# A change to a kernel

A Trainium2 kernel in raw Bass. Each change is traced through the code before it is run; then its result is given, and at the end why.

## The inputs

From the reference program:

~~~python
kernel_name = 'mk_gnn_resnorm_d4_gnn_r16_a76f2f'
~~~

The reference program's inputs, by name, type and shape:

~~~text
x: float32 [6250, 256]
src: int32 [100000]
dst: int32 [100000]
edge_attr_128: float32 [100000, 128]
edge_weight: float32 [100000]
L0_gnn_W: float32 [256, 256]
L0_gnn_b: float32 [256]
L1_gnn_W1: float32 [256, 256]
L1_gnn_b1: float32 [256]
L1_gnn_W2: float32 [256, 256]
L1_gnn_b2: float32 [256]
L1_gnn_eps: float32 []
L1_gnn_gamma: float32 [256]
L1_gnn_beta: float32 [256]
L2_gnn_eps: float32 [1]
L2_gnn_W1: float32 [256, 256]
L2_gnn_b1: float32 [256]
L2_gnn_g1: float32 [256]
L2_gnn_be1: float32 [256]
L2_gnn_W2: float32 [256, 256]
L2_gnn_b2: float32 [256]
L2_gnn_g2: float32 [256]
L2_gnn_be2: float32 [256]
L3_gnn_w_W: float32 [256, 256]
L3_gnn_w_b: float32 [256]
L3_gnn_ew_W: float32 [128, 256]
L3_gnn_ew_b: float32 [256]
L3_gnn_a_W: float32 [768, 1]
L3_gnn_a_b: float32 [1]
~~~

## The kernel

This version passes the check below. Parts that the changes do not touch are left out, as marked.

~~~python
from contextlib import ExitStack
import concourse.bass as bass
from concourse import mybir
P = 128
ALU = mybir.AluOpType
ACT = mybir.ActivationFunctionType
F32 = mybir.dt.float32
I32 = mybir.dt.int32
BF16 = mybir.dt.bfloat16
U8 = mybir.dt.uint8
AX_X = mybir.AxisListType.X
N_NODES = 6250
# ... lines 13 to 24 left out
G = 8
RG = 4
R = G * RG
BIN = 16
FULL = BIN * P
SLOTS = T * BIN
SUMS = SLOTS + T
GROUPS = SLOTS // G
ROUNDS = (T - 1) // 2
PADS = T * FULL - N_EDGES
MOST_SLOTS = (N_EDGES + T * (P - 1)) // P
ITERS = -(-MOST_SLOTS // R)
# ... lines 37 to 47 left out
RING_USES = [-(-GROUPS // RG), -(-GROUPS // RG), GROUPS // RG, GROUPS // RG, 0]
assert PADS >= 0 and CH <= P and CH % BIN == 0 and GROUPS % RG == 2 and 2 * G == BIN and R == 2 * BIN
# ... lines 50 to 66 left out
NJ = -(-T // 2)
# ... lines 68 to 73 left out
def wait(eng, sem, n):
    if not isinstance(n, int) or n > 0:
        eng.wait_ge(sem, n)
# ... lines 77 to 111 left out
def quarters(r):
    return range(2, RG) if isinstance(r, int) and r < 0 else range(RG)
def group_of(r, k):
    return r * RG + (k + 2)
def bin_of(r, k):
    return r * 2 + (1 + k // 2)
def sums_until(layer, r, k):
    return r * (2 * BIN + 2) + (layer * SUMS + (BIN + 1) * (1 + k // 2) + (k % 2) * (G + 1))
# ... lines 120 to 126 left out
def ring_group_3(b, u, k):
    return b, u * RG + k
# ... lines 129 to 131 left out
def gnn_program(nc, a, out):
    with ExitStack() as ctx:
# ... lines 134 to 143 left out
        tile_src = sb("tile_src", [P, SUMS + 1], I32)
        tile_dst = sb("tile_dst", [P, SUMS + 1], I32)
# ... lines 146 to 156 left out
        ident = sb("ident", [P, P])
        iota = sb("iota", [P, P])
        ones = sb("ones", [P, P])
        before = sb("before", [P, P])
# ... lines 161 to 248 left out
        bin_tile = [tile[:, 0:SUMS].rearrange("p (b i) -> p b i", i=BIN + 1) for tile in (tile_src, tile_dst)]
        table_at = [flat_dst[:, 400:400 + SUMS], z1[:, 128:128 + SUMS]]
# ... lines 251 to 258 left out
        ps = ctx.enter_context(nc.psum_tensor("ps", [P, 8, 512], F32))
# ... lines 260 to 263 left out
        def y_pair(j, i):
            bank = 6 if isinstance(j, int) and j >= NJ - 2 else 5
            return ps[:, bank, i * D:(i + 1) * D]
# ... lines 267 to 277 left out
        names = """units_known pads_set list_ready list_in list_psum listed cross_ready lanes_ready chain_psum
# ... lines 279 to 285 left out
          idx_token sel_ready summed added eps_ready
# ... lines 287 to 290 left out
        sem = {n: ctx.enter_context(nc.semaphore(n)) for n in names.split()}
# ... lines 292 to 310 left out
        def ring_filled(layer, r, k):
            n = (2 + k) % RG
            return gathered[n], r * (16 * G) + 16 * G * (layer * RING_USES[n] + 1 + (2 + k) // RG)
        def ring_slots_3(e):
            return slice(e % RG3 * G, (e % RG3 + 1) * G)
        def ring_filled_3(b, e):
            n = e % RG3
            return gathered[n], b * (RG * 16 * G) + 16 * G * (3 * RING_USES[n] + e // RG3 + 1)
# ... lines 319 to 347 left out
        def _(sp):
# ... lines 349 to 356 left out
            sp.dma_start(bc[:, 0, :], a["L0_gnn_b"].rearrange("(a d) -> a d", a=1).to_broadcast([P, D])).then_inc(sem["weights_in"], 16)
            sp.dma_start(ewW[:, :], a["L3_gnn_ew_W"]).then_inc(sem["weights_in"], 16)
            aw = a["L3_gnn_a_W"].rearrange("n o -> (n o)")
            sp.dma_start(bc[:, 1, :], aw[2 * D:3 * D].rearrange("(a d) -> a d", a=1).to_broadcast([P, D])).then_inc(sem["weights_in"], 16)
            sp.dma_start(bc[:, 2, :], a["L3_gnn_ew_b"].rearrange("(a d) -> a d", a=1).to_broadcast([P, D])).then_inc(sem["weights_in"], 16)
# ... lines 362 to 365 left out
            with nc.allow_non_contiguous_dma(reason="a few hundred words, once"):
# ... lines 367 to 370 left out
                for c, v in ((EPS1, a["L1_gnn_eps"]), (EPS2, a["L2_gnn_eps"]), (AB, a["L3_gnn_a_b"])):
                    sp.dma_start(col[:, c:c + 1], v.rearrange("(a d) -> a d", a=1).to_broadcast([P, 1])).then_inc(sem["cols_in"], 16)
# ... lines 373 to 394 left out
            def load_weights(w1, w2, vectors):
# ... lines 396 to 398 left out
                for j, v in enumerate(vectors):
                    sp.dma_start(bc[:, j, :], v.rearrange("(a d) -> a d", a=1).to_broadcast([P, D])).then_inc(sem["weights_in"], 16)
# ... lines 401 to 435 left out
        def _(pool):
            pool.memset(ones[:, :], 1.0).then_inc(sem["consts"], 1)
            pool.memset(ident[:, :], 0.0).then_inc(sem["consts"], 1)
# ... lines 439 to 446 left out
            pool.affine_select(out=ident[:, :], in_=ident[:, :], compare_op=ALU.not_equal, fill=1.0, base=0,
# ... lines 448 to 494 left out
            def fetch_list_3():
# ... lines 496 to 500 left out
                for c in range(UC):
# ... lines 502 to 504 left out
                    pool.tensor_tensor(keys, keys, unit_tile[0:n, c:c + 1].to_broadcast([n, P]), ALU.subtract).then_inc(sem["lanes_ready"], 1)
            def gather(layer):
# ... lines 507 to 509 left out
                wait(pool, sem["summed"], layer * SUMS)
                rows, groups = (ring_3, RG3) if layer == 3 else (ring, RG)
                depth = groups * G
                for s in range(SLOTS3 if layer == 3 else SLOTS):
# ... lines 514 to 517 left out
                    if s >= depth:
                        used = s - depth
                        pool.wait_ge(sem["summed"], layer * SUMS + (used + 1 if layer == 3 else used + used // BIN + 2))
# ... lines 521 to 543 left out
        def _(act):
# ... lines 545 to 579 left out
            def edge_round(i, last=False):
                for u in range(ES):
                    if not (last and u == ES - 1):
# ... lines 583 to 587 left out
            edge_round(SITERS - 1, last=True)
# ... lines 589 to 598 left out
            def normalize_job(n, layer, which):
                def body(j):
# ... lines 601 to 609 left out
                    nc.scalar.activation(pair(ACC, j), ones[:, 0:1].to_broadcast([P, in_job(j) * D]), ACT.Copy,
# ... lines 611 to 655 left out
            def weigh(r, k):
                g, q = group_of(r, k), k % 2
                wait(act, sem["one_ready"], g + 1)
                wait(act, sem["summed"], sums_until(2, r, k - 1))
# ... lines 660 to 742 left out
            def exponentials(g, q):
                wait(act, sem["bias_ready"], g + 1)
                wait(act, sem["run_done"], g - 1)
                wait(act, sem["added"], g * G + (3 * SUMS - G))
# ... lines 747 to 751 left out
            def copy_probs(g, q):
                wait(act, sem["p_psum"], g + 1)
                wait(act, sem["summed"], g * G + (3 * SUMS - G))
# ... lines 755 to 771 left out
            def attend_round(i, b, u):
                last = isinstance(i, int) and i == ITERS - 1
                inside = not isinstance(i, int) or i >= JOB_LAG
                for k in range(RG):
                    g = i * RG + k
                    if not last or k + 1 < RG:
                        exponentials(g + 1, (k + 1) % 2)
                    if not last or k + 1 < RG:
                        copy_probs(g + 1, (k + 1) % 2)
                    if not last or k + 3 < RG:
# ... lines 782 to 802 left out
        def _(pe):
# ... lines 804 to 810 left out
            def order_tiles(n):
# ... lines 812 to 815 left out
                nc.tensor.transpose(ps[0:T, 7, 200:200 + P], row_key, ident[:, :]).then_inc(sem["endT_psum"], 1)
# ... lines 817 to 824 left out
                nc.tensor.matmul(ps[:, 7, 400:400 + T], cols[0:T, 31:32].to_broadcast([T, P]), of_place, start=True, stop=True)
                nc.tensor.matmul(ps[:, 7, 340:340 + T], cols[0:T, 3:4].to_broadcast([T, P]), of_place, start=True,
# ... lines 827 to 835 left out
                for bank, at, val in ((6, 400, bins[0:T, 1:2]), (6, 450, cols[0:T, 17:18]), (7, 400, bins[0:T, 7:8])):
                    nc.tensor.matmul(ps[:, bank, at:at + T], val.to_broadcast([T, P]), ident[0:T, 0:T], start=True, stop=True)
# ... lines 838 to 847 left out
            def turn_list(n):
                for c in (UC, *range(UC)):
                    pe.wait_ge(fetched[c], 16 * (n + 1))
                    m = T if c == UC else CH
                    bank, at = list_home(n, c)
                    for f in range((4, 2)[n]):
                        mm = nc.tensor.transpose(ps[:, bank, at + f * m:at + (f + 1) * m], unit_rows[n][0:m, c, :, f], ident[0:m, 0:m])
                    mm.then_inc(sem["list_psum"], 1)
            def turn(phase, view):
                def body(b, q, nt):
                    wait(pe, sem["xT_sbuf"], b * 2 + (XS[phase] - 2))
                    src = tiles(view, b, nt)
                    for k in range(KC):
                        for j in range(nt):
                            mm = nc.tensor.transpose(ps[:, 2 * q + k, j * P:(j + 1) * P],
                                                     src[:, j, k * P:(k + 1) * P], ident[:, :])
# ... lines 864 to 884 left out
            for k in range(KC):
                for m in range(KC):
                    mm = nc.tensor.transpose(ps[:, 6, k * D + m * P:k * D + (m + 1) * P],
                                             W[:, m, k * P:(k + 1) * P], ident[:, :])
            mm.then_inc(sem["wT_psum"], 1)
            pe.wait_ge(sem["wT_ready"], 1)
            pe.wait_ge(sem["x_head"], 16)
            pe.wait_ge(sem["zeroed"], 5)
            pe.wait_ge(sem["split_ready"], 2)
            def first_rows(b, q, nt):
                if b * SB == HEAD_TILES:
                    pe.wait_ge(sem["x_in"], 32)
                turn(0, X)(b, q, nt)
                wait(pe, sem["xT_sbuf"], b * 2 + 2)
                rows_out(b, nt, lambda k, j: xT[:, q, k, j * P:(j + 1) * P], KC, 4, YB[0], bias16[:, 0, :])
                if b == 3:
                    counts(0)
            each_batch(first_rows)
            pe.wait_ge(sem["cols_in"], 16 * 12)
            for m in range(KC):
                mm = nc.tensor.transpose(ps[:, 6, m * P:(m + 1) * P], ewW[:, m * P:(m + 1) * P], ident[:, :])
            mm.then_inc(sem["ew_psum"], 1)
            pe.wait_ge(sem["lin_ready"], 2)
            for m in range(KC):
                nc.tensor.matmul(ps[:, 6, D:D + P], lin[:, m:m + 1].to_broadcast([P, P]), ewT[:, m * P:(m + 1) * P],
                                 start=(m == 0), stop=(m == KC - 1))
            for m in range(KC):
                mm = nc.tensor.matmul(ps[:, 6, D + P:D + P + 1], col[:, EWB + m:EWB + m + 1].to_broadcast([P, P]),
                                      lin[:, m:m + 1], start=(m == 0), stop=(m == KC - 1))
            mm.then_inc(sem["ew_psum"], 1)
            pe.wait_ge(sem["y_used"], NB)
            def turn_attr(i, u):
                q, n = u % 2, i * ES + u
                wait(pe, attr_in[u % AR], i * (32 * ES // AR) + 32 * (u // AR + 1))
                wait(pe, sem["attrT_sbuf"], n - 1)
                for j in range(EC):
                    mm = nc.tensor.transpose(ps[:, q, j * P:(j + 1) * P], attr[:, u % AR, j, :], ident[:, :])
                mm.then_inc(sem["attrT_psum"], 1)
            def edge_z(i, u):
                q, n = u % 2, i * ES + u
                wait(pe, sem["attrT_sbuf"], n + 1)
                wait(pe, sem["pay_ready"], n - 1)
                for j in range(EC):
                    o = ps[:, 2 + 2 * q + j // 2, (j % 2) * D:(j % 2 + 1) * D]
                    nc.tensor.matmul(o, ones16[:, :], bias16[:, 1, :], start=True, stop=False)
                    mm = nc.tensor.matmul(o, attrT[:, u % 4, j * P:(j + 1) * P], ewW[:, :], start=False, stop=True)
                mm.then_inc(sem["ez_psum"], 1)
            def edge_round(i, last=False):
                for u in range(ES):
                    if not (last and u == ES - 1):
                        turn_attr(i, u + 1)
                    edge_z(i, u)
            turn_attr(0, 0)
            edge_round(0)
            with pe.Fori(1, SITERS - 1) as i:
                edge_round(i)
            edge_round(SITERS - 1, last=True)
            order_tiles(0)
            order_slots_3()
            counts(1)
            order_tiles(1)
            pe.wait_ge(sem["tables_ready"], 2)
            pe.wait_ge(sem["pay_ready"], ESTEPS)
            pe.wait_ge(sem["attrT_sbuf"], ESTEPS)
            turn_list(0)
            def slot_sums(layer, r, k):
                g, n = group_of(r, k), sums_until(layer, r, k)
                first = 1 if k % 2 == 0 else 0
                wait(pe, *ring_filled(layer, r, k))
                wait(pe, sem["sel_ready"], g + (layer * GROUPS + 1))
                if first:
                    wait(pe, sem["cross_ready"], bin_of(r, k) + (layer * T + 1))
                    wait(pe, sem["added"], n - BIN)
                    nc.tensor.matmul(cross_sum, sel_x[:, :], ring[:, (2 + k) % RG * G, 0:D], start=True,
                                     stop=True).then_inc(sem["summed"], 1)
                for j in range(G):
                    if j % 2 == 0:
                        wait(pe, sem["added"], n + j - (G - 2))
                    nc.tensor.matmul(slot_sum(j), sel[:, k % 2, j, :], ring[:, (2 + k) % RG * G + j, 0:D],
                                     start=True, stop=True).then_inc(sem["summed"], 1)
            def slot_sums_3(g, q, b, e):
                wait(pe, *ring_filled_3(b, e))
                wait(pe, sem["sel_ready"], g + (3 * GROUPS + 1))
                for j in range(G):
                    n = g * G + (3 * SUMS + j)
                    if j % 2 == 0:
# ... lines 971 to 979 stand in the diff
                sums_round(r)
            pe.wait_ge(sem["added"], SUMS)
            turn_list(1)
            def turn_pair(layer, j):
                wait(pe, sem["job_in"], JB[layer] + j + 1)
                pe.wait_ge(sem["xT_sbuf"], XS[layer] + j)
                for k in range(KC):
                    for i in range(in_job(j)):
                        mm = nc.tensor.transpose(ps[:, 4, k * D + i * P:k * D + (i + 1) * P],
                                                 acc3[:, 2 * j + i, k * P:(k + 1) * P], ident[:, :])
                mm.then_inc(sem["xT_psum"], 1)
            def columns_pair(layer, j):
                n = in_job(j) * P
                pe.wait_ge(sem["xT_sbuf"], XS[layer] + j + 1)
                wait(pe, sem["z_sbuf"], 2 * (ZB[layer] + j))
                if layer == 1:
                    wait(pe, sem["y_used"], YB[1] + min(j, NJ - 2))
                for m in range(KC):
                    for k in range(KC):
                        mm = nc.tensor.matmul(ps[:, 5, m * D:m * D + n], W[:, k, m * P:(m + 1) * P],
                                              job_xT[layer][:, k * D:k * D + n], start=(k == 0), stop=(k == KC - 1))
                mm.then_inc(sem["z_psum"], 1)
            def rows_pair(j):
                pe.wait_ge(sem["z_sbuf"], 2 * (ZB[1] + j + 1))
                if j >= NJ - 1:
                    pe.wait_ge(sem["y_used"], YB[1] + j)
                for i in range(in_job(j)):
                    o = y_pair(j, i)
                    nc.tensor.matmul(o, ones16[:, :], bias16[:, 0, :], start=True, stop=False)
                    for k in range(KC):
                        mm = nc.tensor.matmul(o, job_z[:, k * D + i * P:k * D + (i + 1) * P], W[:, KC + k, :], start=False,
                                              stop=(k == KC - 1))
                mm.then_inc(sem["y_psum"], 1)
            for r in range(-1, ROUNDS):
                for k in quarters(r):
                    slot_sums(1, r, k)
                    j = r - 1
                    if j == 0 and k == 1:
                        pe.wait_ge(sem["weights_in"], WEIGHTS[1])
                        pe.wait_ge(sem["bias_split"], 1)
                    if j >= 0 and k == 1:
                        turn_pair(1, j)
                    if j >= 0 and k == 2:
# ... lines 1023 to 1028 stand in the diff
            rows_pair(NJ - 2)
            columns_pair(1, NJ - 1)
            rows_pair(NJ - 1)
            for r in range(-1, ROUNDS):
                for k in quarters(r):
                    slot_sums(2, r, k)
                    j = r - 1
                    if j == 0 and k == 1:
                        pe.wait_ge(sem["weights_in"], WEIGHTS[2])
                    if j >= 0 and k == 1:
# ... lines 1039 to 1044 stand in the diff
            def turn_list_3(c):
                n = min(P, SLOTS3 - c * P)
                pe.wait_ge(sem["lanes_ready"], c + 1)
                for i, f in enumerate((0, 1, 3)):
                    mm = nc.tensor.transpose(list_3(c, i), rows_3[c][0:n, :, f], ident[0:n, 0:n])
                mm.then_inc(sem["list_psum"], 1)
            pe.wait_ge(sem["added"], 3 * SUMS)
            for c in range(UC - 1):
                turn_list_3(c)
            def slot_tiles_3():
                pe.wait_ge(sem["past_ready"], 1)
                h = SLOTS3 // 2
                nc.tensor.matmul(ps[:, 2, 0:h], ones[0:T, :], past_3[:, 0:h], start=True, stop=True)
                nc.tensor.matmul(ps[:, 3, 0:h], ones[0:T, :], past_3[:, h:], start=True, stop=True).then_inc(sem["past_psum"], 1)
            def lin2b(b, q, nt):
                if b == 4:
                    pe.wait_ge(sem["listed"], 2 * UC + 1)
                    turn_list_3(UC - 1)
                if b == 1:
                    pe.wait_ge(sem["listed"], 2 * UC + 6)
                if b == 8:
                    slot_tiles_3()
                pe.wait_ge(sem["bn_applied"], (b + 1) * KC)
                columns_out(b, q, nt, lambda k: ztf[:, k, nodes(b, nt * P)], KC, ZB["2b"])
            each_batch(lin2b)
            def turn_back(b, q, nt):
                pe.wait_ge(sem["bn_applied"], (NB + b + 1) * KC)
                wait(pe, sem["back_used"], b - 1)
                for j in range(nt):
                    for k in range(KC):
                        c = (j % 2) * D + k * P
                        src = ztf[:, k, nodes(b, nt * P)][:, j * P:(j + 1) * P]
                        mm = nc.tensor.transpose(ps[:, 2 * q + j // 2, c:c + P], src, ident[:, :])
                mm.then_inc(sem["back_psum"], 1)
            each_batch(turn_back)
            pe.wait_ge(sem["back_used"], NB)
            pe.wait_ge(sem["weights_in"], WEIGHTS[3])
            def node_rows(b, q, nt):
                wait(pe, sem["rows_done"], b + (ROWS[2] + 1))
                turn(3, acc3)(b, q, nt)
                wait(pe, sem["xT_sbuf"], b * 2 + (XS[3] + 2))
                rows_out(b, nt, lambda k, j: xT[:, q, k, j * P:(j + 1) * P], 0, 4, YB[3])
            each_batch(node_rows)
            pe.wait_ge(sem["s1_ready"], 1)
            nc.tensor.transpose(ps[0:T, 6, 0:P], s1[:, :], ident[:, :]).then_inc(sem["c_psum"], 1)
            pe.wait_ge(sem["c_ready"], 1)
            h = SLOTS3 // 2
            for j in range(2):
                nc.tensor.matmul(ps[:, 4 + j, 0:h], before[0:T, :], reset[0:T, j * h:(j + 1) * h], start=True,
                                 stop=True).then_inc(sem["c_psum"], 1)
            pe.wait_ge(sem["c_ready"], 4)
            def turn_logits(g, q):
                wait(pe, sem["mask_logit"], g + 1)
                wait(pe, sem["sel_ready"], g + (3 * GROUPS - 1))
                for j in range(G):
                    mm = nc.tensor.transpose(att_bank(q)[:, j * P:(j + 1) * P], logit[:, j, :], ident[:, :])
                mm.then_inc(sem["t_psum"], 1)
            def turn_probs(g, q):
                wait(pe, sem["probT_ready"], (g + 1) * G)
                for j in range(G):
                    mm = nc.tensor.transpose(att_bank(q)[:, j * P:(j + 1) * P], probT[:, j, :], ident[:, :])
                mm.then_inc(sem["p_psum"], 1)
            turn_logits(0, 0)
            turn_logits(1, 1)
            turn_probs(0, 0)
            slot_sums_3(0, 0, 0, 0)
            turn_logits(2, 0)
            def attend_round(i, b, u):
                last = isinstance(i, int) and i == ITERS - 1
                for k in range(RG):
# ... lines 1115 to 1123 stand in the diff
            chain = {"dve_chain": 0, "branch_chain": 0}
            linked = ["dve_chain"]
            def link(ins):
                n = linked[0]
                chain[n] += 1
                ins.then_inc(sem[n], 1)
                dve.wait_ge(sem[n], chain[n])
            v = nc.vector
            link(v.memset(X[:, T - 1, :], 0.0))
            v.memset(key[0][96:P, :], NO_NODE).then_inc(sem["zeroed"], 1)
            v.memset(key[1][96:P, :], NO_NODE).then_inc(sem["zeroed"], 1)
            v.memset(run[0][96:P, :], 0.0).then_inc(sem["zeroed"], 1)
            v.memset(attr[96:P, :, :, :], 0.0).then_inc(sem["zeroed"], 1)
            v.memset(next_key[:, :], NO_NODE).then_inc(sem["zeroed"], 1)
            for rec in (meta_src, meta_dst):
                link(v.memset(rec[:, 0:5, :], 0.0))
                v.memset(rec[:, 0:5, 1], NO_EDGE).then_inc(sem["pads_set"], 1)
            dve.wait_ge(sem["keys_in"], KEYS_IN)
            dve.wait_ge(sem["consts"], 5)
            link(v.tensor_copy(pay_src[:, :, 2], run[0]))
            link(v.tensor_copy(pay_src[:, :, 0], key[1]))
            link(v.tensor_copy(pay_src[:, :, 1], key[0]))
            def tile_counts(n, which):
                link(v.tensor_scalar(ibuf, key[which], 7, None, ALU.arith_shift_right))
                link(v.tensor_copy(bucket, ibuf))
                if n == 1:
                    link(v.tensor_tensor(run[0][:, 0:COLS - 1], bucket[:, 1:], bucket[:, 0:COLS - 1], ALU.is_lt))
                    link(v.tensor_scalar(next_key[:, :], next_key[:, :], 7, None, ALU.arith_shift_right))
                    link(v.tensor_copy(unordered[:, 0:1], next_key[:, :]))
                    link(v.tensor_tensor(run[0][:, COLS - 1:], unordered[:, 0:1], bucket[:, COLS - 1:], ALU.is_lt))
                    link(v.tensor_reduce(unordered[:, 1:2], run[0], AX_X, ALU.add))
                with dve.Fori(0, T) as b:
                    v.tensor_scalar(mask[:, bass.ds(b, 1), :].rearrange("p o c -> p (o c)"), bucket,
                                    iota[:, bass.ds(b, 1)], None, ALU.is_equal, ALU.add,
                                    accum_out=small[:, which, bass.ds(b, 1)]).then_inc(sem["counted"], 1)
                dve.wait_ge(sem["prefix"], n + 1)
                link(v.tensor_copy(small[:, 5, :], ps[:, 7, 0:T]))
                if n == 1:
                    v.tensor_scalar(seen[:, :], ps[:, 7, 120:121], 1.0, None, ALU.min).then_inc(sem["order_known"], 1)
                    dve.wait_ge(sem["order_known"], 1)
                v.tensor_copy(small[:, 2, :], ps[:, 7, 64:64 + T]).then_inc(sem["prefix_out"], 1)
                dve.wait_ge(sem["prefix_out"], n + 1)
            def cut(into, x, add=0.0):
                link(v.tensor_scalar(small[:, 3, :].bitcast(I32), x, add, None, ALU.add))
                link(v.tensor_scalar(small[:, 3, :].bitcast(I32), small[:, 3, :].bitcast(I32), 7, None, ALU.arith_shift_right))
                link(v.tensor_copy(into, small[:, 3, :].bitcast(I32)))
            def bases():
                link(v.tensor_tensor_scan(row_starts, ones[:, 0:T], small[:, 2, :], 0.0, ALU.mult, ALU.add))
                link(v.tensor_tensor(row_starts, row_starts, small[:, 2, :], ALU.subtract))
                link(v.scalar_tensor_tensor(small[:, 5, :], small[:, 5, :], float(FRONT - 1), row_starts, ALU.add, ALU.add))
            def spare_rows():
                link(v.tensor_scalar(mv[:, 1, 5:6], lane_no[:, :], float(COLS), float(LIST - EP * COLS), ALU.mult, ALU.add))
                link(v.tensor_scalar(pos, slot_no[:, 0:COLS], mv[:, 1, 5:6], None, ALU.add))
            def order_rows(n):
                end = slice(T - 1, T)
                cut(row_units, small[:, 2, :], float(P - 1))
                link(v.tensor_scalar(row_units, row_units, 1.0, None, ALU.max))
                link(v.tensor_copy(row_whole, small[:, 2, :]))
                link(v.tensor_scalar(row_whole[:, end], row_whole[:, end], float(PADS), None, ALU.add))
                link(v.tensor_scalar(row_from, row_whole, -float(FULL), 0.0, ALU.add, ALU.max))
                link(v.tensor_scalar(row_need, row_whole, -1.0, float(FULL), ALU.mult, ALU.add))
                link(v.tensor_scalar(row_need, row_need, 0.0, None, ALU.max))
                for total, part in ((row_filled, row_from), (row_line, row_need)):
                    link(v.tensor_tensor_scan(total, ones[:, 0:T], part, part[:, end], ALU.mult, ALU.add))
                    link(v.tensor_copy(total[:, end], part[:, end]))
                link(v.tensor_tensor(row_from, row_filled, row_from, ALU.subtract))
                link(v.tensor_scalar(row_flag, row_whole, float(FULL), None, ALU.is_le))
                link(v.tensor_tensor(row_line, row_line, row_need, ALU.subtract))
                link(v.tensor_tensor(row_line, row_line, row_filled, ALU.subtract))
                link(v.tensor_tensor(row_line, row_line, row_flag, ALU.mult))
                link(v.tensor_tensor(row_line, row_line, row_filled, ALU.add))
                link(v.scalar_tensor_tensor(row_key, row_line, 128.0, iota[:, 0:T], ALU.mult, ALU.add))
                link(v.tensor_scalar(row_key[:, end], row_key[:, end], -float(T), None, ALU.add))
                v.scalar_tensor_tensor(row_key, row_flag, 64.0, row_key, ALU.mult, ALU.add).then_inc(sem["ends_ready"], 1)
                dve.wait_ge(sem["ends_ready"], n + 1)
            def col_of(i, n=1):
                return cols[0:T, i:i + n]
            ONE, NEED, UNITS, ID, SUPPLY, STARTS, WHOLE, FLAG, FILLED, LINE, FROM, KEY = range(12)
            ORDER, NEEDED, BEGIN, GIVER, GIVEN, A, B = range(12, 19)
            PLACE, GIVER_PLACE, OWN, OWN_AT, GIVER_AT, OWN_FIRST, GIVER_FIRST, MIXED, ID2, GIVER2, BEGIN3, END3, AT3, ID3 = range(20, 34)
            def order_tiles(n):
# ... lines 1205 to 1286 left out
                link(v.tensor_copy(table_at[n][:, SLOTS:SUMS], ps[:, 6, 450:450 + T]))
# ... lines 1288 to 1328 left out
            def take_list(n):
# ... lines 1330 to 1333 left out
                link(v.tensor_tensor(given[:, 1, :], given[:, 1, :], table_at[n][:, SLOTS:SUMS], ALU.subtract))
                for c in range(UC):
                    dve.wait_ge(sem["list_psum"], n * (UC + 1) + c + 2)
                    bank, at = list_home(n, c)
                    found = ps[:, bank, at:at + fields * CH].rearrange("p (f s) -> p f s", f=fields)
# ... lines 1339 to 1366 left out
            def rank_block(which, block, c0, c1):
                base = (which * (len(BLOCKS) - 1) + block) * T
                for b in range(T):
# ... lines 1370 to 1372 left out
                    v.tensor_tensor_scan(run[b % 2][:, c0:c1], ones[:, 0:1].to_broadcast([P, c1 - c0]), mask[:, b, c0:c1],
# ... lines 1374 to 1384 left out
            def rows_from(bank, b, nt, into, add, signal):
                src = psf[:, 512 * bank:512 * bank + nt * D].rearrange("p (t d) -> p t d", d=D)
# ... lines 1387 to 1441 left out
            def select(layer, r, k):
# ... lines 1443 to 1445 left out
                else:
                    wait(dve, sem["summed"], sums_until(layer, r, k - 1))
                into, done = (other, "one_ready") if layer == 2 else (sel[:, k % 2, :, :], "sel_ready")
                v.tensor_tensor(into, node_no.rearrange("p (o e) -> p o e", o=1).to_broadcast([P, G, P]),
                                m[:, bass.ds(g * G, G), 1:2].to_broadcast([P, G, P]), ALU.is_equal).then_inc(sem[done], 1)
                if k % 2 == 0:
                    b = bin_of(r, k)
                    lane = lane_x[layer % 2][:, bass.ds(b, 1)]
                    if layer == 2:
                        weight = m[:, bass.ds(g * G, 1), 2:3].rearrange("p o f -> p (o f)")
                        wait(dve, sem["summed"], sums_until(2, r, k - 1))
# ... lines 1457 to 1466 left out
            def accumulate(layer, r, k):
                first = 1 if k % 2 == 0 else 0
                into = registers((tile_src, tile_dst, tile_src)[layer], sums_until(0, r, k), G + first)
                n = sums_until(layer, r, k)
                if first:
                    dst = ACC[:, bass.ds(into[0], D)]
                    wait(dve, sem["summed"], n + 1)
                    wait(dve, sem["added"], n)
                    v.tensor_tensor(dst, cross_sum, dst, ALU.add).then_inc(sem["added"], 1)
                for j in range(G):
# ... lines 1477 to 1479 left out
                    wait(dve, sem["added"], n + first + j)
                    v.tensor_tensor(dst, slot_sum(j), dst, ALU.add).then_inc(sem["added"], 1)
            def aggregate(layer, r, during):
                last = isinstance(r, int) and r == ROUNDS - 1
                inside = not isinstance(r, int) or r >= 1
                for k in quarters(r):
                    if not (last and k == RG - 1):
                        if k < RG - 1:
# ... lines 1488 to 1493 left out
            def aggregate_all(layer, during):
# ... lines 1495 to 1497 left out
                dve.wait_ge(sem["added"], (layer + 1) * SUMS)
# ... lines 1499 to 1617 left out
            def over_batch(vec, nt):
                return vec.rearrange("p (o d) -> p o d", o=1).to_broadcast([P, nt, D])
# ... lines 1620 to 1697 left out
            def edge_values(i, k, b, e):
                g = i * RG + k
# ... lines 1700 to 1708 left out
            def maxima(i, k, s):
                g, q = i * RG + k, k % 2
# ... lines 1711 to 1731 left out
            def after(i, k, n):
                return (i, k + n) if k + n < RG else (i + 1, k + n - RG)
            def attend(i, k, b, u, last):
                g, q = i * RG + k, k % 2
                into = tile_sums(tile_src, i, k)
                dve.wait_ge(sem["corr_ready"], g + 1)
                for j in range(G):
                    n = i * R + (3 * SUMS + k * G + j)
# ... lines 1740 to 1742 left out
                    wait(dve, sem["added"], n)
                    v.scalar_tensor_tensor(dst, dst, corr[:, q, j:j + 1], slot_sum(j), ALU.mult,
                                           ALU.add).then_inc(sem["added"], 1)
                    if 2 <= j <= MAX_STEPS + 2 and (not last or k + 2 < RG):
                        maxima(*after(i, k, 2), j - 2)
                    if j == 3 and (not last or k + 3 < RG):
# ... lines 1749 to 1774 left out
            def attend_round(i, b, u):
                last = isinstance(i, int) and i == ITERS - 1
                inside = not isinstance(i, int) or i >= JOB_LAG
                for k in range(RG):
                    attend(i, k, b, u, last)
# ... lines 1780 to 1793 left out
            dve.wait_ge(sem["added"], 3 * SUMS + SLOTS3)
# ... lines 1795 to 1823 left out
~~~

## The check

Each version is built for the chip and then run in the instruction-level simulator with its race detector on. The run must end, and the outputs must be finite and agree with the reference within bounds. A version can fail by a data race, a semaphore race, a deadlock, NaN or inf, wrong values, a read of memory that it has not written, or a refusal by the build. The simulator fills memory that was never written with NaN and refuses most reads of bytes that still belong to an earlier tile.

## Change 1, to the kernel above

~~~diff
--- before.py
+++ after.py
@@ -971,9 +971,18 @@
                         wait(pe, sem["added"], n - G + min(2, G - j))
                     nc.tensor.matmul(slot_sum(j), sel[:, q, j, :], ring_3[:, ring_slots_3(e), 0:D][:, j, :],
                                      start=True, stop=True).then_inc(sem["summed"], 1)
+            def keep_warm(bank):
+                nc.tensor.matmul(ps[:, bank, :].rearrange("p (j e) -> p j e", e=P), ident[:, :],
+                                 ident[:, :].rearrange("p (o e) -> p o e", o=1).to_broadcast([P, 4, P]), start=True, stop=True)
+            def warm_until_next(layer, r, k):
+                n = sums_until(layer, r, k) + (1 if k % 2 == 0 else 0)
+                for bank in range(4):
+                    wait(pe, sem["added"], n + 2 * bank + 2)
+                    keep_warm(bank)
             def sums_round(r):
                 for k in quarters(r):
                     slot_sums(0, r, k)
+                    warm_until_next(0, r, k)
             for r in range(-1, 1):
                 sums_round(r)
             with pe.Fori(1, ROUNDS) as r:
@@ -1023,6 +1032,8 @@
                         columns_pair(1, j)
                     if j >= 0 and k == 3:
                         rows_pair(j)
+                    if j < 0 or k < 2:
+                        warm_until_next(1, r, k)
             turn_pair(1, NJ - 2)
             columns_pair(1, NJ - 2)
             turn_pair(1, NJ - 1)
@@ -1039,6 +1050,8 @@
                         turn_pair(2, j)
                     if j >= 0 and k == 2:
                         columns_pair(2, j)
+                    if j < 0 or k != 2:
+                        warm_until_next(2, r, k)
             for j in (NJ - 2, NJ - 1):
                 turn_pair(2, j)
                 columns_pair(2, j)
@@ -1115,9 +1128,15 @@
                     g = i * RG + k
                     if not last or k + 1 < RG:
                         turn_probs(g + 1, (k + 1) % 2)
+                        wait(pe, sem["added"], g * G + (3 * SUMS + 2))
+                        keep_warm(0)
                         slot_sums_3(g + 1, (k + 1) % 2, *ring_group_3(b, u, k + 1))
                     if not last or k + 3 < RG:
                         turn_logits(g + 3, (k + 1) % 2)
+                    if not last or k + 1 < RG:
+                        wait(pe, sem["added"], (g + 1) * G + (3 * SUMS + 2))
+                        keep_warm(0)
+                        keep_warm(0)
             all_rounds_3(pe, attend_round)
         @block.vector
         def _(dve):
~~~

### Trace

1. Hunks in order.
 - Hunk 1 adds `keep_warm(bank)`, a matmul of `ident` against a broadcast `ident` into all 512 fp32 of `ps[:, bank, :]`. It adds `warm_until_next`, which waits on `added` and warms banks 0 to 3, and calls it after each `slot_sums(0, r, k)`.
 - Hunk 2 calls it in layer 1 where `j < 0 or k < 2`.
 - Hunk 3 calls it in layer 2 where `j < 0 or k != 2`.
 - Hunk 4, in PE's `attend_round`, adds an `added` wait plus one warm of bank 0 before `slot_sums_3(g+1)`, and a second wait plus two warms after `turn_logits(g+3)`.
 - No new semaphore, SBUF buffer or increment appears.

2. Is the new matmul legal? The stationary operand is `ident[:, :]`, [128,128] fp32. The moving operand is [128,4,128] with a zero step in the middle, 512 elements. The output is `ps[:, bank, :]` viewed as [128,4,128], 2048 bytes, one bank. The Trainium skill limits a matmul to 512 output columns and one bank, and TensorE writes PSUM, so it fits exactly. Partitions come from dim 0 in all three operands. `ident` is built by Pool before any transposes and is read by PE in `turn`, `turn_pair` and later in `turn_logits`, so its bytes are written and kept.

3. Which banks hold the slot sums? The definition of `slot_sum` is left out. The printed lines give strong evidence: D is 2·P (`k * D + m * P` with KC blocks), so eight sums take 2048 fp32, four banks. `slot_sums` waits only at even j for `n + j - (G - 2)`, so a pair j, j+1 is freed together. Pairs PE and DVE can work on at once must lie in different banks, so pair p in bank p is the layout that fits. Banks 4, 5 and 6 belong to `turn_pair`, `columns_pair` and `y_pair`. If the eight sums fill banks 0 to 3, `cross_sum` lies elsewhere; its line is not printed.

4. Does the warm in layers 0 to 2 overwrite a sum not yet read? First trip, r = -1, k = 2: `sums_until(0,-1,2)` = -34 + 17·2 = 0, first = 1, so n = 1. The waits are 3, 5, 7, 9. DVE's `accumulate` posts the cross as add 1, slots 0 and 1 as adds 2 and 3, slots 2 and 3 as 4 and 5, up to 9. So `added >= 3` means bank 0 has been read. Next, k = 3: sums_until = -34 + 34 + 9 = 9, first = 0, waits 11, 13, 15, 17; slot 0 is add 10, slot 1 is add 11. Exact again.

5. Middle trip, layer 1, r = 5, k = 1: 170 + SUMS + 17 + 9 = SUMS + 196, first 0, waits SUMS + 198 onward, the same alignment. Last trip of layer 0: the 6250 nodes give T = 49, ROUNDS = 24, SUMS = 833. At r = 23, k = 3, n = 782 + 34 + 9 = 825 and the last wait is 833, which is all DVE will post. The following `pe.wait_ge(sem["added"], SUMS)` asks for the same. No count overshoots.

6. Can the warm result be read as a sum, or collide with a later read? Between two groups of a layer, the next reader of bank b waits on `summed` from the next group's matmul, issued after the warm. The Trainium skill states that MATMULs start and complete in program order, so the warm has finished by then. The warm posts nothing, so `summed` counts stay aligned. Its `start=True` clears written bits in banks 0 to 3, but every slot matmul is itself `start=True, stop=True`; no accumulation is open there.

7. Does the stricter wait deadlock layers 0 to 2? After the warm, PE has seen every add of group k. The old code reached the same point inside `slot_sums(k+1)`: at j = 6 it waits `n + 6 - 6 = n`, all earlier adds. So only the first six slots of group k+1, and its cross, are now issued later. Could DVE need one of those before finishing `accumulate(k)`? `select(k+1)` waits `sums_until(layer, r, k)` in layers 0 and 1, and in layer 2 where k+1 is even, the sums of groups up to k-1. `weigh` on ACT uses the same kind of bound, `sums_until(2, r, k - 1)`. Pool's gather reuses a ring slot after `used + used // BIN + 2`, the sum of the group four earlier. All of these were issued before the warm wait.

8. What of the jobs between groups? In layer 1 at k = 1 the order is `slot_sums`, `turn_pair`, warm; `columns_pair` comes after `slot_sums(2)`, whose j = 6 already needed all adds of k = 1. So a DVE or ACT job that waits for `columns_pair` cannot have preceded those adds in the old program. At k = 2 and 3 of layer 1, and at k = 2 of layer 2, no warm is added. In layer 2 at k = 3 nothing stands between the warm and the next group, apart from the final round, where `turn_pair(2, NJ - 2)` follows. That job is pair 23, outside the j = r - 1 range that runs up to 22, and it reads the accumulators the last adds complete. The `during` lines on DVE are left out; nothing printed makes the last adds need that pair.

9. Layer 3, first wait: before `slot_sums_3(g+1)` PE waits `g*G + 3*SUMS + 2`. Inside, j = 0 has n = (g+1)·8 + 3·SUMS and waits n - 8 + 2, the same number. For g = 0 it is 3·SUMS + 2, with `slot_sums_3(0, ...)` issued before the loop. Slots 0 and 1 of group g have been read, so bank 0 is free.

10. Layer 3, second wait: after `turn_logits(g+3)`, `(g+1)*G + 3*SUMS + 2`, slots 0 and 1 of group g+1. This now precedes `turn_probs(g+2)`, formerly issued earlier; this is a real reordering. DVE must finish `attend(g)` and two adds of `attend(g+1)`. `attend(g)` runs `maxima` for g+2, whose logits PE turned in round g-1. `maxima` for g+3 starts at j = 2 of `attend(g+1)`, after the two adds, and its transpose is already issued.

11. Does `corr_ready` g+2 need `turn_probs(g+2)`? Its producer is left out. ACT's round g runs `exponentials(g+1)` and `copy_probs(g+1)`, the latter waiting `p_psum` g+2, given by `turn_probs(g+1)` early in PE's round g. `copy_probs(g+2)` needs the moved transpose, and it belongs to ACT's next round. `exponentials(g+1)` itself waits for adds through group g-1. No printed edge closes a cycle. In the final round the guard `k + 1 < RG` keeps g+1 inside the last group.

12. Pre-layer users of the banks: `turn_list` has hidden homes, but its reader, `take_list`, is on DVE's queue, which also posts the adds; chunks consumed during a layer are not visible. Slot sums already write those banks in full.

13. Weighing: the counts match at first, middle and last trips, and no open accumulation is harmed. The riskiest new access is the write of bank 0 at the end of a layer 3 round, closed by `wait(pe, sem["added"], (g + 1) * G + (3 * SUMS + 2))`. The remaining doubt is the hidden producer of `corr_ready` and the hidden PSUM layout. The forecast is that the version passes.

Verdict before the run: it passes the check (chance of passing: 87 in 100).

### Result

The version passed the check. It also gave the right result on a Trainium2 chip.

## Why change 1 passed

A near version failed with a data race:

~~~text
PsumBankConflict: PSUM bank conflict (core 0): PE WRITE(ps) and the earlier DVE READ(ps) both use PSUM bank 0, partitions 0-31, and nothing orders them: the earlier instruction is DVE instruction #6929 and engine PE is only synchronized with DVE instructions through #6927.
[cut]
~~~

From that version to this one:

~~~diff
--- before.py
+++ after.py
@@ -1129,4 +1129,5 @@
                     if not last or k + 1 < RG:
                         turn_probs(g + 1, (k + 1) % 2)
+                        wait(pe, sem["added"], g * G + (3 * SUMS + 2))
                         keep_warm(0)
                         slot_sums_3(g + 1, (k + 1) % 2, *ring_group_3(b, u, k + 1))
~~~

The likeliest break is the new write of bank 0 in `attend_round`. `keep_warm(0)` fills the whole bank, which on the likely layout of `slot_sum` (definition left out) holds slots 0 and 1.

What keeps it right is `wait(pe, sem["added"], g * G + (3 * SUMS + 2))`. It passes only after DVE's two adds for slots 0 and 1 of group g. For g = 0 the count is `3 * SUMS + 2`, and `slot_sums_3(0, 0, 0, 0)` was issued before the loop.

The near version lacks only that line. For g ≥ 1 the second wait of the trip before, `(g + 1) * G + (3 * SUMS + 2)` with that trip's g, has the same value, so the removed line matters at g = 0. There no printed `added` wait covers slots 0 and 1 before the warm. The message fits: a PE write and an earlier DVE read in bank 0, with PE synchronized only through #6927 and the read at #6929. It does not name the lines; the pair is likely the first warm and a `scalar_tensor_tensor` of group 0.

The rule, from the message and the Trainium skill's PSUM page, is that two engines' accesses to one bank and quadrant must be ordered. In layers 0 to 2 the waits `n + 2 * bank + 2` do the same per bank.

The trace in hindsight. Step 9 decided it: the first wait equals the j = 0 wait of `slot_sums_3(g+1)`, `g*G + 3*SUMS + 2`, and it treats g = 0 separately. One statement is false as written: step 8 says that no warm is added at k = 2 and 3 of layer 1 and at k = 2 of layer 2. That holds only for j >= 0; at r = -1 and r = 0 the guard `j < 0` adds the warm there too, where no job runs. 

Step 13 names the write "at the end of a layer 3 round" as riskiest; the near run points to the earlier warm, which step 9 had closed. Step 9 does not remark that for g ≥ 1 the preceding round's wait already gives the same count.

Steps 3, 5, 8, 11 and 12 rest partly on left-out lines: the slot layout, T, `during`, the producer of `corr_ready`, and the list homes. The pass shows no deadlock from the later `turn_probs(g+2)`, and no conflict in the hidden layout in the checked run. The chip result is reported separately.

To carry over. When filler matmuls are added to a PSUM bank that another engine drains, check each one for a wait covering the last read of that bank, above all in the first trip, where no earlier trip's wait stands in for it.
